# A change to a kernel

A Trainium2 kernel in Tile for eight cores. Each change is traced through the code before it is run; then its result is given, and at the end why.

## The inputs

From the reference program:

~~~python
kernel_name = 'mk_audio_tower_d1_tok_audfeat768_r4_b19ad9'
~~~

The reference program's inputs, by name, type and shape, before any split over the cores:

~~~text
x: bfloat16 [32, 125, 192]
L0_tok_w: bfloat16 [192, 1]
L0_tok_b: bfloat16 [1]
L0_attn_w_qkv: bfloat16 [576, 192]
L0_attn_b_qkv: bfloat16 [576]
L0_attn_w_proj: bfloat16 [192, 192]
L0_attn_b_proj: bfloat16 [192]
L0_attn_sw_qkv: bfloat16 [576]
L0_attn_sw_proj: bfloat16 [192]
L0_attn_s_a1: bfloat16 [1]
L0_attn_s_attn: bfloat16 [1]
L0_attn_s_a2: bfloat16 [1]
L0_attn_s_a3: bfloat16 [1]
L0_ffn_scale: bfloat16 [192]
L0_ffn_gate_w: bfloat16 [16, 192]
L0_ffn_gate_b: bfloat16 [16]
L0_ffn_w1: bfloat16 [16, 192, 384]
L0_ffn_b1: bfloat16 [16, 384]
L0_ffn_w2: bfloat16 [16, 192, 192]
L0_ffn_b2: bfloat16 [16, 192]
~~~

## The kernel

This version passes the check below. Parts that the changes do not touch are left out, as marked.

~~~python
import contextlib
import ml_dtypes
import numpy as np
import concourse.bass as bass
from concourse import mybir
BF = mybir.dt.bfloat16
F16 = mybir.dt.float16
F32 = mybir.dt.float32
I8 = mybir.dt.int8
I16 = mybir.dt.int16
U16 = mybir.dt.uint16
I32 = mybir.dt.int32
ALU = mybir.AluOpType
ACT = mybir.ActivationFunctionType
AX = mybir.AxisListType
NB, N, C, KEEP = 4, 125, 192, 88
H, DH = 12, 16
E, TOPK, INTER = 16, 4, 192
G, GB = 2, 2
T = GB * KEEP
HW = 96
NT = -(-GB * H * KEEP // 128)
N0 = 128
NP = (G * T - N0) // 2
TILES = [slice(0, N0), slice(N0, G * T, 2), slice(N0 + 1, G * T, 2)]
C0 = 0.35815147
QOFF = 192.0
ALPHA, LIMIT, EPS = 1.702, 7.0, 1e-5
SILU_CAP = ALPHA * LIMIT / (1.0 + float(np.exp(-ALPHA * LIMIT)))
def input_shard_spec():
    return {"x": (("core_a", "core_b", "hbm"), None, None)}
ORDER = [
    19, 17, 52, 18, 20, 33, 1, 34, 21, 54, 0, 53, 22, 55, 23, 35, 27, 10, 56, 11, 46, 45, 37, 57, 25, 39, 24, 12,
    26, 36, 3, 38, 15, 47, 58, 13, 16, 40, 50, 62, 41, 61, 14, 29, 42, 43, 48, 60, 51, 28, 59, 31, 4, 49, 5, 44,
    63, 2, 32, 8, 66, 94, 30, 64, 68, 9, 96, 6, 100, 65, 67, 71, 69, 81, 70, 72, 78, 79, 73, 84, 80, 76, 74, 77,
    82, 75, 83, 103, 86, 88, 7, 85, 104, 105, 91, 106, 90, 107, 109, 89, 108, 110, 87, 92, 119, 129, 130, 131,
    132, 133, 93, 111, 153, 113, 112, 134, 115, 135, 120, 114, 154, 117, 155, 193, 136, 116, 118, 156, 194, 97,
    157, 139, 195, 158, 196, 217, 137, 138, 95, 122, 159, 197, 218, 198, 219, 163, 160, 199, 203, 161, 140, 141,
    123, 220, 142, 98, 162, 101, 221, 99, 143, 124, 200, 144, 222, 201, 223, 202, 145, 146, 164, 165, 147, 224,
    166, 167, 168, 204, 148, 169, 205, 170, 206, 227, 225, 171, 149, 150, 207, 127, 208, 209, 226, 228, 172, 210,
    229, 173, 230, 174, 151, 175, 152, 121, 102, 211, 231, 177, 232, 178, 233, 212, 176, 234, 213, 125, 179, 214,
    215, 180, 235, 181, 236, 237, 182, 238, 128, 239, 183, 216, 241, 184, 185, 187, 242, 240, 186, 188, 189, 126,
    191, 190, 245, 267, 192, 244, 243, 268, 246, 269, 270, 248, 247, 250, 271, 321, 322, 323, 249, 325, 327, 272,
    273, 251, 252, 275, 253, 326, 254, 332, 276, 274, 334, 328, 336, 324, 333, 278, 338, 277, 255, 279, 280, 281,
    343, 314, 256, 335, 345, 257, 337, 347, 339, 282, 258, 344, 283, 284, 348, 346, 313, 349, 315, 354, 350, 259,
    355, 260, 356, 285, 286, 287, 288, 261, 262, 358, 289, 360, 365, 352, 359, 357, 290, 367, 361, 329, 263, 316,
    368, 291, 369, 264, 318, 292, 340, 370, 317, 366, 330, 294, 293, 319, 371, 376, 265, 372, 378, 296, 295, 266,
    351, 297, 380, 320, 377, 363, 298, 373, 300, 382, 379, 387, 299, 381, 383, 301, 362, 303, 341, 304, 389, 306,
    388, 331, 391, 302, 393, 392, 390, 305, 353, 385, 394, 398, 400, 402, 364, 307, 399, 374, 308, 309, 375, 404,
    409, 403, 411, 342, 405, 413, 310, 384, 311, 395, 396, 401, 410, 412, 415, 407, 312, 414, 453, 420, 422, 406,
    424, 386, 416, 421, 397, 423, 408, 425, 426, 431, 433, 427, 432, 454, 417, 435, 436, 437, 429, 418, 455, 438,
    442, 444, 446, 465, 428, 434, 458, 448, 457, 466, 456, 440, 449, 467, 468, 439, 469, 460, 419, 447, 470, 459,
    472, 445, 430, 443, 462, 441, 461, 451, 450, 473, 471, 452, 463, 474, 475, 476, 464, 477, 479, 480, 481, 482,
    483, 484, 478, 485,
]
OTHER = {1, 25, 27, 28, 32, 36, 38, 59, 62, 74, 77, 80, 83, 89, 93, 96, 97, 135, 149, 152, 153, 178, 180, 210, 216, 217, 223, 240, 242, 247, 248, 268, 331, 353, 364, 375, 397, 430, 441, 455, 457}
class Plan:
    GAP = {
        "VV": 0.13, "AA": 0.14, "PP": 0.05, "EE": 0.0, "VA": 0.14, "AV": 0.15, "AE": 0.17, "AP": 0.18,
        "EA": 0.2, "EV": 0.2, "VE": 0.2, "PV": 0.18, "VP": 0.17, "PE": 0.2, "PA": 0.18, "EP": 0.2,
    }
    BANKS = (3, 2, 1)
    def __init__(self):
        self.ops = []
        self.first_up = 1 << 30
        self.alts = {}
        self.res = []
    def add(self, eng, dur, deps, fn, ready=0.0, after=None, pool=None, reads=None, alt=None):
        if alt:
            self.alts[len(self.ops)] = alt
            if len(self.ops) in (OTHER or ()):
                eng, dur = alt
            letter, inner = eng, fn
            fn = lambda: inner(letter)
        self.ops.append((eng, dur, list(deps), fn, ready, after, pool, reads))
        return len(self.ops) - 1
    def times(self, order):
        ops = self.ops
        readers = {}
        for i, o in enumerate(ops):
            if o[7] is not None:
                readers.setdefault(o[7], []).append(i)
        free, start, end, last = {}, {}, {}, {}
        held = [[None] * n for n in self.BANKS]
        count = [0] * len(self.BANKS)
        for i in order:
            eng, dur, deps, _, ready, after, pool, reads = ops[i]
            t = max(ready, free.get(eng, 0.0))
            for d in deps:
                t = max(t, end[d] + self.GAP[ops[d][0] + eng])
            if after:
                t = max(t, end[after[0]] + after[1])
            if reads is not None:
                if reads in last and ops[last[reads]][0] != eng:
                    t = max(t, end[last[reads]] + self.GAP[ops[last[reads]][0] + eng])
                last[reads] = i
            if pool is not None:
                slot = count[pool] % self.BANKS[pool]
                count[pool] += 1
                if held[pool][slot] is not None:
                    for r in readers[held[pool][slot]]:
                        t = max(t, end[r] + self.GAP[ops[r][0] + eng])
                held[pool][slot] = i
            start[i], end[i] = t, t + dur
            free[eng] = t + dur
        return start, end
    def emit(self, filler, warm_from, dense_to, dense_from):
        order = ORDER or range(len(self.ops))
        start, end = self.times(order)
        pe, started = warm_from, False
        for i in order:
            if self.ops[i][0] == "E":
                t = start[i]
                if t > warm_from and not started:
                    for _ in range(int((t - max(pe, warm_from)) * (0.75 if t < dense_to else 0.6 if t < dense_from else 1.0) / 0.06)):
                        filler()
                pe = end[i]
                started = started or i == self.first_up
            self.ops[i][3]()
def kernel(tc, ins, outs):
    nc = tc.nc
    out = outs[0]
    x = ins["x"]
    V, S, P, PE = nc.vector, nc.scalar, nc.gpsimd, nc.tensor
    def const(name, arr, dt):
        np_dt = {BF: ml_dtypes.bfloat16, F32: np.float32}[dt]
        return nc.inline_tensor(np.ascontiguousarray(arr).astype(np_dt), name=name)
    negt = np.where(np.arange(N)[None, :] < np.arange(N)[:, None], -1e-30, 0.0)
    headmask = np.zeros((128, 6))
    for h in range(6):
        headmask[16 * h : 16 * h + 16, h] = 1
    linone = np.zeros((32, 2, E * INTER))
    linone[0, 1] = 1
    f32pack = np.zeros((128, 128 + N + 6))
    f32pack[:, :128] = np.eye(128)
    f32pack[:N, 128 : 128 + N] = negt
    f32pack[:, 128 + N :] = headmask
    d_f32 = const("c_f32", f32pack, F32)
    d_iota = const("c_iota", np.broadcast_to(np.arange(KEEP), (N, KEEP)), BF)
    d_ones = const("c_ones", np.ones((1, 4 * T)), BF)
    pad1 = np.zeros((32, T))
    pad1[0] = 1
    d_pad1 = const("c_pad1", pad1, BF)
    d_zero = const("c_zero", np.zeros((1, GB * 12 * HW)), BF)
    d_linone = const("c_linone", linone.reshape(32, -1), BF)
    with (
        tc.sbuf_pool(name="const", bufs=1) as cp,
        tc.sbuf_pool(name="work", bufs=1) as wpool,
        tc.sbuf_pool(name="moe", bufs=6) as mp,
        tc.psum_pool(name="ps0", bufs=3) as pp0,
        tc.psum_pool(name="ps1", bufs=2) as pp1,
        tc.psum_pool(name="hot", bufs=1) as hot_,
        tc.psum_pool(name="acc", bufs=1) as ap_,
    ):
        head = contextlib.ExitStack()
        hp = head.enter_context(tc.sbuf_pool(name="head", bufs=1))
        marks = {}
        def after(a, b):
            info = mybir.DependencyInfo(mybir.DependencyClass.NoSync, mybir.DependencyReason.DATA)
            tc.add_manual_dep(a.ins, b.ins.name, info, reason="issue order")
        flip = [0]
        def ps(shape, dt=F32, name="ps", g=None):
            if g is None:
                flip[0] ^= 1
                g = flip[0]
            return (pp0, pp1)[g].tile(shape, dt, name=name, tag="ps")
        plan = Plan()
        blk = contextlib.ExitStack()
        blk.enter_context(tc.block(schedule_with_timeline_sim=True))
        xs = cp.tile([N, NB, C], BF, name="xs")
        xnT = [cp.tile([HW + 1, 2, T], BF, name=f"xnT{g}") for g in range(G)]
        nc.sync.dma_start(xs[:], x.rearrange("b t c -> t b c"))
        col = lambda ap: ap.rearrange("(k p) -> p k", p=HW)
        pm = lambda ap: ap.rearrange("(p k) -> p k", p=HW)
        wtok = hp.tile([N, C], BF, name="wtok")
        nc.scalar.dma_start(wtok[:], ins["L0_tok_w"].rearrange("c o -> o c").broadcast_to([N, C]))
        cf = cp.tile([128, 128 + N + 6], F32, name="cf")
        nc.sync.dma_start(cf[:], d_f32[:])
        identf = cf[:, 0:128]
        negT = cf[0:N, 128 : 128 + N]
        hmask = cf[:, 128 + N :]
        fsc = cp.tile([HW, 2], BF, name="fsc")
        wrA = hp.tile([HW, 6, C], BF, name="wrA")
        wrB = hp.tile([HW, 2, C], BF, name="wrB")
        nc.sync.dma_start(wrA[:], ins["L0_attn_w_qkv"].rearrange("(p k) c -> p k c", p=HW))
        iota = hp.tile([N, KEEP], BF, name="iota")
        tokb = cp.tile([128, 1], BF, name="tokb")
        scal = cp.tile([128, 4], BF, name="scal")
        pcA = hp.tile([HW, 2, 6], BF, name="pcA")
        pcB = hp.tile([HW, 2, 2], BF, name="pcB")
        swq = cp.tile([HW, 4], BF, name="swq")
        rsc = hp.tile([KEEP, 2, C], BF, name="rsc")
        with nc.allow_non_contiguous_dma(reason="small parameter columns"):
            P.dma_start(tokb[:], ins["L0_tok_b"][None, :].broadcast_to([128, 1]))
            nc.scalar.dma_start(pcA[:, 0, :], pm(ins["L0_attn_sw_qkv"]))
            nc.scalar.dma_start(iota[:], d_iota[:])
            P.dma_start(pcA[:, 1, :], pm(ins["L0_attn_b_qkv"]))
            P.dma_start(scal[:, 0:1], ins["L0_attn_s_a1"][None, :].broadcast_to([128, 1]))
            P.dma_start(scal[:, 2:3], ins["L0_attn_s_a2"][None, :].broadcast_to([128, 1]))
            P.dma_start(scal[:, 1:2], ins["L0_attn_s_attn"][None, :].broadcast_to([128, 1]))
            P.dma_start(scal[:, 3:4], ins["L0_attn_s_a3"][None, :].broadcast_to([128, 1]))
            for g in range(G):
                nc.sync.dma_start(xnT[g][HW : HW + 1], d_ones[:, 0 : 2 * T].rearrange("o (z t) -> o z t", z=2))
            nc.sync.dma_start(swq[:], col(ins["L0_attn_sw_qkv"][0 : 2 * C]))
        nc.sync.dma_start(wrB[:], ins["L0_attn_w_proj"].rearrange("(p k) c -> p k c", p=HW))
        nc.sync.dma_start(rsc[:, 0, :], ins["L0_attn_sw_qkv"][None, 2 * C : 3 * C].broadcast_to([KEEP, C]))
        nc.sync.dma_start(rsc[:, 1, :], ins["L0_attn_sw_proj"][None, :].broadcast_to([KEEP, C]))
        with nc.allow_non_contiguous_dma(reason="small parameter columns"):
            nc.sync.dma_start(pcB[:, 0, :], pm(ins["L0_attn_sw_proj"]))
            nc.sync.dma_start(pcB[:, 1, :], pm(ins["L0_attn_b_proj"]))
        S.preload_act_table_set("natural_log_exp_and_others")
        Q = [cp.tile([HW, 2 * 1360], BF, name=f"Q{g}") for g in range(G)]
        VB = [cp.tile([KEEP, GB, 12 * HW], F16, name=f"VB{g}") for g in range(G)]
        ohp = [cp.tile([N, GB, 3 * KEEP], BF, name=f"ohp{g}") for g in range(G)]
        xlT = [cp.tile([HW, 2, T], BF, name=f"xlT{g}") for g in range(G)]
        oT = cp.tile([HW + 1, G, 2, T], BF, name="oT")
        tT = [[cp.tile([128, T], BF, name=f"tT{g}{z}") for z in range(2)] for g in range(G)]
        tL = [[cp.tile([HW, T], BF, name=f"tL{g}{z}") for z in range(2)] for g in range(G)]
        epst = cp.tile([128, 4], F32, name="epst")
        hz = cp.tile([128, 128], BF, name="hz")
        V.memset(hz[:], 0.0)
        V.memset(epst[:, 3:4], 128.0)
        V.memset(epst[:, 0:1], EPS)
        V.memset(epst[:, 1:2], 2.0**-40)
        V.memset(epst[:, 2:3], EPS * EPS)
        for g in range(G):
            V.memset(ohp[g][:, :, 0:KEEP], 0.0)
            V.memset(ohp[g][:, :, 2 * KEEP :], 0.0)
        for g in range(G):
            for c0, c1 in ((528, 672), (1200, 1360), (1888, 2032), (2560, 2624)):
                (V, P)[g].memset(Q[g][:, c0:c1], 0.0)
        acc = lambda name: ap_.tile([128, 2, 512], F32, name=name, tag="acc")
        hot = hot_.tile([128, 512], F32, name="hot")
        def heat(w, src, n, behind=None):
            for _ in range(n):
                i = PE.matmul(hot[:, 400 : 400 + src.shape[-1]], lhsT=w, rhs=src, start=True, stop=True)
                if behind is not None:
                    after(i, behind)
        add = plan.add
        def copy(e, dst, src):
            {"A": S.copy, "V": V.tensor_copy, "P": P.tensor_copy}[e](dst, src)
        def scaled(e, dst, src, scale):
            if e == "A":
                S.activation(dst, src, ACT.Copy, scale=scale)
            elif e == "V":
                V.tensor_scalar(dst, src, scale, None, ALU.mult)
            else:
                P.tensor_scalar(dst, src, scale, 1.0, ALU.mult, ALU.mult)
        def ts(*a):
            P.tensor_scalar(*a, ALU.mult, ALU.mult)
        VP = lambda e: V if e == "V" else P
        D = [{"hold": {}} for _ in range(G)]
        hs = cp.tile([KEEP, G, 2, C], BF, name="hs")
        sfb = cp.tile([128, 1], F32, name="sfb")
        i_sfb = add("V", 0.07, [], lambda: V.tensor_copy(sfb[:], tokb[:]), 12.5)
        def rank_tokens(g):
            h_ = D[g]["hold"]
            f = lambda name, shape, dt=F32: hp.tile(shape, dt, name=f"{name}{g}")
            sc, rank, tmp = f("sc", [N, GB]), f("rank", [N, GB]), f("tmp", [N, GB, C])
            ttr = [
                add(
                    "V",
                    0.33,
                    [i_sfb],
                    lambda i=i: V.tensor_tensor_reduce(
                        tmp[:, i, :], xs[:, g * GB + i, :], wtok[:], 1.0, sfb[0:N], ALU.mult, ALU.add, sc[:, i : i + 1]
                    ),
                    12.3,
                )
                for i in range(GB)
            ]
            hold = {}
            def tr():
                p = hold["p"] = ps([N, GB, N], F32, "scB", g=g)
                for i in range(GB):
                    PE.transpose(p[:, i, :], sc[:, i : i + 1].broadcast_to([N, N]), identf[0:N, 0:N])
            t = add("E", 0.44, ttr, tr, 12.8, pool=g)
            h_["oh"] = []
            for i in range(GB):
                r = add(
                    "V",
                    0.26,
                    [t],
                    lambda i=i: V.scalar_tensor_tensor(
                        tmp[:, i, 0:N], hold["p"][:, i, :], sc[:, i : i + 1], negT, ALU.subtract, ALU.is_gt, accum_out=rank[:, i : i + 1]
                    ),
                    reads=t,
                )
                h_["oh"].append(
                    add(
                        "V",
                        0.15,
                        [r],
                        lambda i=i: V.tensor_scalar(ohp[g][:, i, KEEP : 2 * KEEP], iota[:], rank[:, i : i + 1], None, ALU.is_equal),
                        13.6,
                    )
                )
        def norm1(g):
            h_ = D[g]["hold"]
            f = lambda name, shape, dt=F32: hp.tile(shape, dt, name=f"{name}{g}")
            st, mv, rstd, nb = f("st", [N, GB, 6]), f("mv", [N, GB, 2]), f("rstd", [N, GB]), f("nb", [N, GB])
            xnf, xh, xl = f("xnf", [N, GB, C]), f("xh", [N, GB, C], BF), f("xl", [N, GB, C], BF)
            ag = []
            for i in range(GB):
                b = add("V", 0.27, [], lambda i=i: V.bn_stats(st[:, i, :], xs[:, g * GB + i, :]), 11.95)
                ag.append(add("V", 0.07, [b], lambda i=i: V.bn_aggr(mv[:, i, :], st[:, i, :])))
            r = add("A", 0.19, ag, lambda: S.activation(rstd[:], mv[:, :, 1], ACT.Ln, bias=epst[0:N, 0:1]), 12.6)
            r = add("A", 0.1, [r], lambda: S.activation(rstd[:], rstd[:], ACT.Exp, scale=-0.5))
            n_ = add("V", 0.07, [r], lambda: V.scalar_tensor_tensor(nb[:], mv[:, :, 0], -1.0, rstd[:], ALU.mult, ALU.mult))
            hi, full = [], []
            def high(e, i):
                a = xs[:, g * GB + i, :]
                if e == "A":
                    S.activation(xh[:, i, :], a, ACT.Identity, bias=nb[:, i : i + 1], scale=rstd[:, i : i + 1])
                else:
                    V.tensor_scalar(xh[:, i, :], a, rstd[:, i : i + 1], nb[:, i : i + 1], ALU.mult, ALU.add)
            def whole(e, i):
                VP(e).tensor_scalar(
                    xnf[:, i, :], xs[:, g * GB + i, :], rstd[:, i : i + 1], nb[:, i : i + 1], ALU.mult, ALU.add
                )
# ... lines 321 to 327 left out
                def mm(src=src, hold=hold):
                    p = hold["p"] = ps([HW, 2, T], F32, "gx", g=g)
                    for z in range(2):
                        for i in range(GB):
                            PE.matmul(
                                p[:, z, i * KEEP : i * KEEP + KEEP],
                                lhsT=src[:, i, z * HW : z * HW + HW],
                                rhs=ohp[g][:, i, KEEP : 2 * KEEP],
                                start=True,
                                stop=True,
                            )
                m = add("E", 0.2, [*dep, *h_["oh"]], mm, pool=g)
                h_["x"].append(add("A", 0.39, [m], lambda e, dst=dst, hold=hold: copy(e, dst, hold["p"][:]), reads=m, alt=alt))
        wtq = [cp.tile([HW + 1, 3 * C], BF, name=f"wtq{z}") for z in range(2)]
        wtp = cp.tile([HW + 1, 2, C], BF, name="wtp")
        def quant(n, name, wr, pc, ready, deps, osc_):
            f = lambda nm, shape, dt=F32: hp.tile(shape, dt, name=f"{nm}{name}")
# ... lines 345 to 347 left out
            def inv():
                V.tensor_copy(swf[:], pc[:, 0, :])
                V.reciprocal(rsw[:], swf[:])
            r = add("V", 0.33, [], inv, ready[0])
            def bias(e):
                eng = VP(e)
                eng.tensor_tensor(bsw[:], pc[:, 1, :], rsw[:], ALU.mult)
                if osc_ is not None:
                    eng.tensor_scalar(bsw[:], bsw[:], osc_, 1.0, ALU.mult, ALU.mult)
                eng.tensor_copy(wi[:, :, 0, HW], bsw[:])
                eng.tensor_tensor(wi[:, :, 1, HW], bsw[:], wi[:, :, 0, HW], ALU.subtract)
            done = [add("P", 0.6, [r, *deps], bias, ready[1], alt=("V", 0.6))]
            for j in range(n // 2):
                def w8_(e, j=j):
                    for k in range(2):
                        scaled(e, w8[j][:, k, :], wr[:, 2 * j + k, :], rsw[:, 2 * j + k : 2 * j + k + 1])
# ... lines 364 to 380 left out
                def tr(z=z, hold=hold):
                    p = hold["p"] = ps([HW + 1, 6, HW], BF, "pw", g=z)
                    for j in range(6):
                        PE.transpose(p[:, j, :], wi[:, j, z, :], identb[0:HW, 0:HW])
# ... lines 385 to 390 left out
        def quant_proj():
            wi, done = quant(2, "p", wrB, pcB, (16.2, 16.5, 14.6), [i_sf], rs2[0:HW])
            hold = {}
            def tr():
                p = hold["p"] = ps([HW + 1, 2, 2, HW], BF, "pwp", g=1)
                for z in range(2):
                    for j in range(2):
                        PE.transpose(p[:, z, j, :], wi[:, j, z, :], identb[0:HW, 0:HW])
            t = add("E", 0.25, [*done, i_identb], tr, pool=1)
            dst = wtp[:].rearrange("c z (p k) -> c z p k", k=2)
            return add("A", 0.45, [t], lambda e: copy(e, dst, hold["p"][:].rearrange("c z k p -> c z p k")), reads=t, alt=("V", 0.47))
        for g in range(G):
            nc.sync.dma_start(VB[g][:], d_zero[:].bitcast(F16).rearrange("o (b c) -> o b c", b=GB).broadcast_to([KEEP, GB, 12 * HW]))
        identb = cp.tile([128, 128], BF, name="identb")
        identh = cp.tile([128, 128], F16, name="identh")
        i_identb = add("V", 0.13, [], lambda e: copy(e, identb[:], identf), 12.7, alt=("P", 0.25))
        i_identh = add("P", 0.25, [], lambda e: copy(e, identh[:], identf), 12.7, alt=("V", 0.13))
        sf = cp.tile([128, 4], F32, name="sf")
        rs = cp.tile([128, 4], F32, name="rs")
        s1, sa, s2, s3 = (sf[:, i : i + 1] for i in range(4))
        rs1, rsa, rs2, rs3 = (rs[:, i : i + 1] for i in range(4))
        dv = cp.tile([128, 28], F32, name="dv")
        iv = cp.tile([128, 3], I32, name="iv")
        cell = lambda i: dv[:, i : i + 1]
        scl = cp.tile([HW, 4], F32, name="scl")
        rsf = cp.tile([KEEP, 2, C], F32, name="rsf")
        n0I = cp.tile([128, 128], BF, name="n0I")
# ... lines 418 to 420 left out
        def scalars0():
            V.tensor_copy(sf[:], scal[:])
            V.reciprocal(rs[:], sf[:])
        def scalars1():
            ts(cell(1), rsa, 0.6931, 1.0)
            ts(cell(2), rsa, 0.96963238 / C0, 1.0)
            ts(cell(3), rsa, rsa, 1.0 / C0)
            ts(cell(0), s1, s1, 0.25)
            ts(cell(0), cell(0), rsa, 1.0)
            ts(cell(20), sa, 64.0, 1.0)
            ts(cell(19), s1, rs2, 0.5)
        def scalars2():
            V.tensor_copy(iv[:], dv[:, 1:4])
            V.tensor_copy(dv[:, 4:7], iv[:])
            V.tensor_tensor(cell(7), cell(1), cell(4), ALU.is_gt)
            V.tensor_tensor(dv[:, 8:10], dv[:, 2:4], dv[:, 5:7], ALU.is_lt)
            V.tensor_tensor(cell(10), cell(4), cell(7), ALU.add)
            V.tensor_tensor(dv[:, 11:13], dv[:, 5:7], dv[:, 8:10], ALU.subtract)
            V.reciprocal(cell(13), n0_)
# ... lines 440 to 463 left out
            def mm():
                pz = hold["p"] = ps([KEEP, 2, C], F32, "gh", g=g)
                for z in range(2):
                    for i in range(GB):
                        b = g * GB + i
                        o = KEEP * (1 - i) + z
                        PE.matmul(
                            pz[:, z, :], lhsT=ohp[g][:, i, o : o + 2 * KEEP - z : 2], rhs=xs[:, b, :], start=i == 0, stop=i == GB - 1
                        )
            i = plan.add("E", 0.39, [dep], mm, pool=g)
            D[g]["hold"]["hs"] = plan.add("A", 0.37, [i], lambda e: copy(e, hs[:, g], hold["p"][:]), reads=i, alt=("V", 0.47))
        gw = cp.tile([E, 2, HW + 1], BF, name="gw")
        fs1 = cp.tile([HW + 1, 2], F32, name="fs1")
        gwT = cp.tile([HW + 1, 2, E], BF, name="gwT")
        w1t = cp.tile([128, 2, 2, E * INTER], BF, name="w1t")
        w2 = cp.tile([128, 24, C], BF, name="w2")
        b2t = cp.tile([E, C], BF, name="b2t")
# ... lines 481 to 505 left out
        def gate_weights():
            i = add("P", 0.15, [], lambda: P.tensor_copy(fs1[0:HW], fsc[:]), 18.0)
            hold = {}
            def tr():
                p = hold["p"] = ps([HW + 1, 2, E], BF, "gT", g=0)
                for z in range(2):
                    PE.transpose(p[:, z, :], gw[:, z, :], identb[0:E, 0:E])
            t = add("E", 0.2, [i_identb], tr, 18.0, pool=0)
            return add(
                "V", 0.12, [i, t], lambda: V.tensor_copy(gwT[:], hold["p"][:]), reads=t
            )
        res0 = cp.tile([N0, C], BF, name="res0")
        res12 = cp.tile([NP, 2, C], BF, name="res12")
        base0 = cp.tile([N0, C], F32, name="base0")
        base12 = cp.tile([NP, 2, C], F32, name="base12")
        res = [res0[:], res12[:, 0, :], res12[:, 1, :]]
        baseT = [base0[:], base12[:, 0, :], base12[:, 1, :]]
        fwT = cp.tile([E, G * T], BF, name="fwT")
        fwD = [nc.dram_tensor(f"fwD{g}", [E, T], BF) for g in range(G)]
        base_ = [None] * G
        warm = cp.tile([128, 1], F32, name="warm")
        def wtile(g, shape, dt, name, tag=None):
            return wpool.tile(list(shape), dt, name=f"{name}_{g}", tag=f"{tag or name}_{g}")
        def qkv(g):
# ... lines 530 to 534 left out
                def mm(j=j, hold=hold):
                    p = hold["p"] = ps([HW, 2, T], F32, "pqk", g=g)
                    for zo in range(2):
                        c0 = j * C + zo * HW
                        ops_ = [(wtq[zi][:, c0 : c0 + HW], xnT[g][:, zi, :]) for zi in range(2)]
                        ops_ += [(wtq[zi][0:HW, c0 : c0 + HW], xlT[g][:, zi, :]) for zi in range(2)]
                        for k, (l, r) in enumerate(ops_):
                            PE.matmul(p[:, zo, :], lhsT=l, rhs=r, start=k == 0, stop=k == 3)
# ... lines 543 to 559 left out
            for h in range(6):
# ... lines 561 to 563 left out
                h_["qk"].append(
                    add(
# ... lines 566 to 568 left out
                        lambda e, dst=dst, h=h: scaled(e, dst, src, hmask[0:HW, h : h + 1]),
                        alt=("P", 0.52) if h % 2 else ("A", 0.48),
                    )
                )
        def scores(g):
# ... lines 574 to 584 left out
            for t0, n in ((0, 4), (4, 4), (8, 5), (13, 4)):
                hold = {}
                def mm(t0=t0, n=n, hold=hold):
                    pss = hold["p"] = ps([128, 5, KEEP], F32, "pss", g=g)
                    for k in range(n):
                        cl = contrib[t0 + k]
                        for ci, (l, r) in enumerate(cl):
                            PE.matmul(pss[:, k, :], lhsT=l, rhs=r, start=ci == 0, stop=ci == len(cl) - 1)
                def evict(t0=t0, n=n, hold=hold):
                    S.activation(t16[:, t0 : t0 + n, :], hold["p"][:, 0:n, :], ACT.Relu, bias=epst[:, 3:4], scale=cq)
                i = plan.add("E", 0.08 * n, last, mm, pool=g)
                last = [i]
                i = plan.add("A", 0.53 if n == 4 else 0.6, [i, i_dv1], evict, reads=i)
                D[g]["hold"]["t16"].append(i)
            D[g]["hold"]["pss"] = last[0]
# ... lines 600 to 610 left out
            d["e"] = tl("e", F16)
            d["zz"] = t16.bitcast(F16) if hasattr(t16, "bitcast") else t16[:].bitcast(F16)
            d["sm"] = tl("sm", F32, (128, NT))
            d["si4"] = tl("si4", F16, (128, NT, 4))
# ... lines 615 to 617 left out
            def mm():
                pv = hold["p"] = ps([KEEP, GB, C], F32, "pv", g=g)
                for i in range(GB):
                    c0 = i * KEEP
                    mm_ = [(xnT[g][:, zi, c0 : c0 + KEEP], wtq[zi][:, 2 * C : 3 * C]) for zi in range(2)]
                    mm_ += [(xlT[g][:, zi, c0 : c0 + KEEP], wtq[zi][0:HW, 2 * C : 3 * C]) for zi in range(2)]
                    for k, (l, r) in enumerate(mm_):
                        PE.matmul(pv[:, i, :], lhsT=l, rhs=r, start=k == 0, stop=k == 3)
            v8 = wtile(g, [KEEP, GB, C], I8, "v8")
            vb = VB[g]
            def spread():
                for zo in range(2):
                    blk = vb[:, :, zo * 576 : zo * 576 + 576]
                    src = v8[:, :, zo * HW : zo * HW + HW].rearrange("p b (h d) -> p b h d", d=16)
                    dst = blk[:, :, 0:560].rearrange("p b (h w) -> p b h w", w=112)[:, :, :, 0:16]
                    P.tensor_copy(dst, src[:, :, 0:5, :])
                    P.tensor_copy(blk[:, :, 560:576], src[:, :, 5, :])
# ... lines 635 to 642 left out
        def softmax(g, n0, n1, t_dep):
# ... lines 644 to 655 left out
            PT = h_["PT"]
            def chain(dep, *steps):
                for eng, dur, fn, *alt in steps:
                    dep = [plan.add(eng, dur, dep if isinstance(dep, list) else [dep], fn, alt=alt[0] if alt else None)]
                return dep[0]
            def to_q(e):
                if e == "A":
                    S.activation(q, xi, ACT.Identity, bias=qoff, scale=nrx0)
                else:
                    P.tensor_scalar(q, xi, nrx0, qoff, ALU.mult, ALU.add)
            c = chain(
                [*t_dep, i_dv],
                ("V", 0.25 * f, lambda e: VP(e).tensor_tensor(m1, t[:, :, 0:44], t[:, :, 44:88], ALU.max), ("P", 0.63 * f)),
                ("V", 0.16 * f, lambda: V.tensor_tensor(m2, m1[:, :, 0:22], m1[:, :, 22:44], ALU.max)),
                ("V", 0.25 * f, lambda: V.tensor_reduce(mx, m2, AX.X, ALU.max)),
                ("V", 0.1, lambda: V.tensor_scalar(mx4, mx[:, :, None].broadcast_to([128, n, 4]), 255.0, None, ALU.min)),
                ("V", 0.43 * f, lambda e: VP(e).tensor_tensor(v4(xi), v4(t), b4(mx4), ALU.subtract), ("P", 1.5 * f)),
                ("V", 0.31 * f, lambda: V.tensor_scalar(xi, xi, negL, 0.0, ALU.max, ALU.min)),
                ("A", 0.87 * f, to_q, ("P", 0.88 * f)),
            )
            def rem():
                pr = hold2["r"] = acc("pr")
                for k in range(2):
                    cs = slice(k * half, k * half + half)
                    PE.matmul(pr[:, k, 0:half], lhsT=identb[:], rhs=flat(xi)[:, cs], start=True, stop=False)
                    PE.matmul(pr[:, k, 0:half], lhsT=n0I[:], rhs=flat(q)[:, cs], start=False, stop=True)
            def square():
                S.activation(
                    flat(d["y2"]).rearrange("p (k c) -> p k c", k=2), hold2["r"][:, :, 0:half], ACT.Square, bias=bh, scale=ks
                )
            c2 = plan.add("E", 0.65 * f, [c, i_identb], rem, pool=2)
            c2 = plan.add("A", 0.83 * f, [c2], square, reads=c2)
            c2 = plan.add("P", 0.81 * f, [c2], lambda e: (V if e == "V" else P).tensor_scalar(d["zz"], d["y2"], 1.0, cc, ALU.mult, ALU.add), alt=("V", 0.5 * f))
            c3 = plan.add("P", 0.74 * f, [c], lambda e: (V if e == "V" else P).tensor_scalar(pb, q, -128.0, 16256.0 + 128.0 * QOFF, ALU.mult, ALU.add), alt=("V", 0.25 * f))
            c = plan.add("V", 0.44 * f, [c2, c3], lambda e_: VP(e_).tensor_tensor(e, d["zz"], pb.bitcast(BF), ALU.mult), alt=("P", 1.5 * f))
            c = chain(
# ... lines 692 to 708 left out
            for t0 in range(0, n, 8):
                m = min(8, n - t0)
                hold = {}
                def tr(t0=t0, m=m, hold=hold):
                    pt = hold["pt"] = ps([KEEP, 8, 128], F16, "pt", g=g)
                    for k in range(m):
                        PE.transpose(pt[:, k, :], pb[:, t0 + k, :].bitcast(F16), identh[:])
                def cp_(e, t0=t0, m=m, hold=hold):
                    dst = PT[:, (n0 + t0) * 128 : (n0 + t0 + m) * 128].rearrange("p (n c) -> p n c", c=128)
                    copy(e, dst, hold["pt"][:, 0:m, :])
                i = plan.add("E", 0.066 * m, [c, i_identh], tr, pool=g)
                outs_.append(plan.add("V", 0.6 if m == 8 else 0.13, [i], cp_, reads=i, alt=("A", 0.9 if m == 8 else 0.17)))
            h_.setdefault("ptdone", []).extend(outs_)
            h_.setdefault("expdone", []).append(cx)
        def mix(g):
# ... lines 724 to 733 left out
            def av():
                po = h_["po"] = ps([HW, 2, T], F32, "po", g=g)
                for i in range(GB):
                    for h in range(12):
                        r0 = i * 1056 + h * 88
                        PE.matmul(
                            po[:, h // 6, KEEP * i : KEEP * i + KEEP],
                            lhsT=vb[:, i, h * HW : h * HW + HW],
                            rhs=PT[:, r0 : r0 + 88],
                            start=h % 6 == 0,
                            stop=h % 6 == 5,
                        )
            def proj():
                pj = h_["pj"] = ps([KEEP, 2, C], F32, "pj", g=g)
                for z in range(2):
                    for zi in range(2):
                        PE.matmul(
                            pj[:, z, :], lhsT=oT[:, g, zi, z::2], rhs=wtp[:, zi, :], start=zi == 0, stop=zi == 1
                        )
            A = plan.add
# ... lines 754 to 762 left out
                j.append(A("V", 0.08, [b_], lambda k=k: V.bn_aggr(mv2[:, k, :], st2[:, k, :])))
            h_["stat"] = j
        def rstd_act(g):
            h_ = D[g]["hold"]
            tsc, r1, _, _ = (h_["sm2"][:, k, :] for k in range(4))
            var = h_["mv2"][:, :, 1]
            i = plan.add("A", 0.19, h_["stat"], lambda: S.activation(tsc, var, ACT.Ln, scale=1.0 + EPS, bias=epst[0:KEEP, 2:3]))
            i = plan.add("A", 0.12, [i], lambda: S.activation(tsc, tsc, ACT.Exp, scale=-0.5))
            j = plan.add("A", 0.19, h_["stat"], lambda: S.activation(r1, var, ACT.Ln, bias=epst[0:KEEP, 0:1]))
            j = plan.add("A", 0.12, [j], lambda: S.activation(r1, r1, ACT.Exp, scale=-0.5))
            h_["tsc"], h_["r1"] = i, j
        def rstd_newton(g):
            h_ = D[g]["hold"]
            var = h_["mv2"][:, :, 1]
            vv = wtile(g, [KEEP, 2, 2], F32, "vv")
            ri = wtile(g, [KEEP, 2, 2], I32, "ri")
            nw = wtile(g, [KEEP, 2, 2], F32, "nw")
            rr = h_["sm2"][:, 0:2, :]
            A = lambda deps, fn: plan.add("V", 0.07, deps, fn)
            i0 = A(h_["stat"], lambda: V.tensor_scalar(vv[:, 0, :], var, 1.0 + EPS, EPS * EPS, ALU.mult, ALU.add))
            i = A(h_["stat"], lambda: V.tensor_scalar(vv[:, 1, :], var, EPS, None, ALU.add))
            i = A([i0, i], lambda: V.tensor_scalar(ri[:], vv[:].bitcast(I32), 1, None, ALU.logical_shift_right))
            i = A([i], lambda: V.tensor_scalar(rr.bitcast(I32), ri[:], -1.0, float(0x5F3759DF), ALU.mult, ALU.add))
            for _ in range(3):
                i = A([i], lambda: V.scalar_tensor_tensor(nw[:], rr, -0.5, rr, ALU.mult, ALU.mult))
                i = A([i], lambda: V.tensor_tensor(nw[:], nw[:], vv[:], ALU.mult))
                i = A([i], lambda: V.scalar_tensor_tensor(rr, nw[:], 1.5, rr, ALU.add, ALU.mult))
            h_["tsc"] = h_["r1"] = i
        def norm(g, table=()):
            h_ = D[g]["hold"]
            tsc = h_["sm2"][:, 0, :]
            tn, h1, mv2 = h_["tn"], h_["h1"], h_["mv2"]
            n_ = [
                plan.add(
                    "V",
                    0.29,
                    [h_["tsc"]],
                    lambda i=i: V.tensor_scalar(tn[:, i, :], h1[:, i, :], mv2[:, i, 0:1], tsc[:, i : i + 1], ALU.subtract, ALU.mult),
                )
                for i in range(2)
            ]
            def tr():
                ptr = h_["ptr"] = ps([HW, 2, T], F32, "ptr", g=g)
                for i in range(2):
                    for z in range(2):
                        PE.transpose(ptr[:, z, i::2], tn[:, i, z * HW : z * HW + HW], identf[0:KEEP, 0:KEEP])
            i = plan.add("E", 0.4, [*n_, i_gate], tr, after=(n_[1], 0.3), pool=g)
            h_["tT"] = []
            h_["tT"].append(
                plan.add("V", 0.31, [i, *table], lambda e: scaled(e, tT[g][0][0:HW, :], h_["ptr"][:, 0, :], fs1[0:HW, 0:1]), reads=i, alt=("A", 0.3))
            )
            h_["tT"].append(plan.add("V", 0.31, [i], lambda e: scaled(e, tT[g][1][0:HW, :], h_["ptr"][:, 1, :], fs1[0:HW, 1:2]), reads=i, alt=("A", 0.3)))
            h_["tL"] = [
                plan.add(
                    "V",
                    0.29,
                    [i, h_["tT"][z]],
                    lambda z=z: V.scalar_tensor_tensor(
                        tL[g][z][:], h_["ptr"][:, z, :], fs1[0:HW, z : z + 1], tT[g][z][0:HW, :], ALU.mult, ALU.subtract
                    ),
                    reads=i,
                )
                for z in range(2)
            ]
        def base(g):
            h_ = D[g]["hold"]
            _, r1, o1, mr = (h_["sm2"][:, k, :] for k in range(4))
            bs = base_[g] = wtile(g, [KEEP, 2, C], F32, "base")
            i = plan.add("P", 0.15, [h_["r1"]], lambda: P.tensor_scalar(o1, r1, 1.0, 1.0, ALU.add, ALU.mult))
            j = plan.add("P", 0.15, [h_["r1"]], lambda: P.tensor_tensor(mr, h_["mv2"][:, :, 0], r1, ALU.mult))
            def half(z):
                P.tensor_scalar(bs[:, z, :], h_["h1"][:, z, :], o1[:, z : z + 1], mr[:, z : z + 1], ALU.mult, ALU.subtract)
                if g == 0:
                    nc.sync.dma_start(base0[z:N0:2, :], bs[0 : N0 // 2, z, :])
                if z == 1:
                    if g == 0:
                        nc.sync.dma_start(base12[0 : KEEP - N0 // 2], bs[N0 // 2 : KEEP])
                    else:
                        nc.sync.dma_start(base12[KEEP - N0 // 2 : NP], bs[:])
            z0 = plan.add("P", 1.0, [i, j], lambda: half(0))
            h_["base"] = plan.add("P", 1.0, [z0], lambda: half(1))
        def gating(g):
            h_ = D[g]["hold"]
            def logits():
                pg = h_["pg"] = hot[0:KEEP, 2 * E * g : 2 * E * g + 2 * E].rearrange("p (z e) -> p z e", z=2)
                for i in range(2):
                    mm_ = [(tT[g][z][0 : HW + 1, i::2], gwT[:, z, :]) for z in range(2)]
                    mm_ += [(tL[g][z][:, i::2], gwT[0:HW, z, :]) for z in range(2)]
                    for k, (l, r) in enumerate(mm_):
                        PE.matmul(pg[:, i, :], lhsT=l, rhs=r, start=k == 0, stop=k == 3)
            w_ = lambda name, shape=(KEEP, 2, E), dt=F32: wtile(g, shape, dt, name)
            gsb, m8, ge, gm, th, gs_, fw = (
                w_("gsb"), w_("m8", (KEEP, 2, 8)), w_("ge"), w_("gm"), w_("th"), w_("gs_", (KEEP, 2)), w_("fw", dt=BF)
            )
            bc = lambda ap: ap.broadcast_to([KEEP, 2, E])
            A = plan.add
            i = A("E", 0.32, [*h_["tT"], *h_["tL"]], logits)
            i = A("V", 0.1, [i], lambda: V.tensor_copy(gsb[:], h_["pg"]))
            h_["pg_free"] = i
            m_ = [A("V", 0.08, [i], lambda k=k: V.max(m8[:, k, :], gsb[:, k, :])) for k in range(2)]
            i = A("V", 0.1, m_, lambda: V.tensor_tensor(ge[:], gsb[:], bc(m8[:, :, 0:1]), ALU.subtract))
            j = A("V", 0.1, m_, lambda: V.tensor_tensor(gm[:], gsb[:], bc(m8[:, :, 3:4]), ALU.is_ge))
            i = A("A", 0.12, [i, *h_.get("table", [])], lambda: S.activation(th[:], ge[:], ACT.Tanh, scale=0.5))
            k = A("V", 0.1, [i], lambda: V.tensor_scalar(ge[:], th[:], -1.0, 1.0, ALU.mult, ALU.add))
            j = A("V", 0.1, [i, j], lambda: V.scalar_tensor_tensor(gm[:], th[:], 1.0, gm[:], ALU.add, ALU.mult))
            k = A("V", 0.27, [k], lambda: V.reciprocal(ge[:], ge[:]))
            k = A("V", 0.1, [k, j], lambda: V.tensor_tensor(ge[:], ge[:], gm[:], ALU.mult))
            j = A("V", 0.1, [k], lambda: V.tensor_reduce(gs_[:], ge[:], AX.X, ALU.add))
            j = A("V", 0.08, [j], lambda: V.reciprocal(gs_[:], gs_[:]))
            j = A("V", 0.1, [j, k], lambda: V.tensor_tensor(fw[:], ge[:], bc(gs_[:, :, None]), ALU.mult))
            def flip_():
                pfw = h_["pfw"] = hot[0:E, 64 + 96 * g : 64 + 96 * g + KEEP].bitcast(BF)
                for i in range(2):
                    PE.transpose(pfw[:, KEEP * i : KEEP * i + KEEP], fw[:, i, :], identb[0:KEEP, 0:KEEP])
            def spread():
                V.tensor_copy(
                    fwT[:, g * T : g * T + T].rearrange("e (q i) -> e i q", i=2), h_["pfw"].rearrange("e (i q) -> e i q", i=2)
                )
                nc.sync.dma_start(fwD[g][:].rearrange("(o m) t -> m o t", o=2), fwT[:, g * T : g * T + T])
                for jj in range(6):
                    r, m0 = jj // 2, 4 * (jj % 2)
                    dst = later()["Wt"][g][:, 4 * jj : 4 * jj + 4, :]
                    for o in range(2):
                        src = fwD[g][8 * o + m0 : 8 * o + m0 + 4, :][None]
                        if r == 1:
                            nc.sync.dma_start(dst[64 * o : 64 * o + 64], src.broadcast_to([64, 4, T]))
                        elif r == 2 * o:
                            nc.sync.dma_start(dst, src.broadcast_to([128, 4, T]))
            i = A("E", 0.2, [j], flip_, after=(j, 0.4))
            h_["fwT"] = A("V", 0.16, [i], spread)
        col_ = lambda p: 3 * (p % 8) + p // 8
        l_free, up_last = [], []
        def up(g, jj):
            h_ = D[g]["hold"]
            lh = {}
            sl_ = lambda: later()["SL"][:, 4 * jj : 4 * jj + 4, g * T : g * T + T]
            acts = []
            for k2 in range(2):
                for lin in range(2):
                    hold = {}
                    def mm(k2=k2, lin=lin, hold=hold):
                        dst = hold["p"] = ps([128, 2, T], F32, ("pgl", "pln")[lin], g=k2)
                        for k in range(2):
                            j = col_(4 * jj + 2 * k2 + k)
                            for z in range(2):
                                PE.matmul(
                                    dst[:, k, :],
                                    lhsT=w1t[:, z, lin, 128 * j : 128 * j + 128],
                                    rhs=tT[g][z][:],
                                    start=z == 0,
                                    stop=z == 1,
                                )
                    def ev_(k2=k2, lin=lin, hold=hold):
                        l = lh.get("l")
                        if l is None:
                            l = lh["l"] = mp.tile([128, 4, T], BF, name="l")
                        if lin:
                            S.copy(l[:, 2 * k2 : 2 * k2 + 2, :], hold["p"][:])
                        else:
                            S.activation(sl_()[:, 2 * k2 : 2 * k2 + 2, :], hold["p"][:], ACT.Silu, scale=ALPHA)
                    i = plan.add("E", 0.36, [*h_["tT"], *up_last], mm, pool=k2)
                    up_last[:] = [i]
                    plan.first_up = min(plan.first_up, i)
                    i = plan.add("A", 0.345, [i, *(l_free[-6:-5] if lin else [])], ev_, reads=i)
                    acts.append(i)
            i = plan.add("V", 0.25, acts, lambda: V.tensor_scalar(lh["l"][:], lh["l"][:], LIMIT + 1.0, 1.0 - LIMIT, ALU.min, ALU.max))
            j = plan.add("V", 0.25, acts, lambda: V.tensor_scalar(sl_(), sl_(), SILU_CAP, 1.0 / ALPHA, ALU.min, ALU.mult))
            h_[jj] = [
                plan.add("V", 0.44, [i, j], lambda e: (V if e == "V" else P).tensor_tensor(sl_(), sl_(), lh["l"][:], ALU.mult), alt=("P", 1.5))
            ]
            l_free.extend(h_[jj])
        def route_w(g, jj, w_lat):
            h_ = D[g]["hold"]
            hh = lambda: L["SL"][:, 4 * jj : 4 * jj + 4, g * T : g * T + T]
            h_["w", jj] = plan.add(
                "V",
                0.44,
                h_[jj],
                lambda e: (V if e == "V" else P).tensor_tensor(hh(), hh(), L["Wt"][g][:, 4 * jj : 4 * jj + 4, :], ALU.mult),
                after=(h_["fwT"], w_lat),
                alt=("P", 1.5),
            )
        yb, y_at = {}, {}
        def down(k, jj, deps):
            n = (N0, NP, NP)[k]
            def mm():
                if jj == 0:
                    yb[k] = acc("y")[0:n, 0, 0:C] if k == 0 else ps([n, C], F32, f"y{k}", g=k % 2)[:]
                    PE.matmul(yb[k], lhsT=fwT[:, TILES[k]], rhs=b2t[:], start=True, stop=False)
                for p in range(4 * jj, 4 * jj + 4):
                    PE.matmul(yb[k], lhsT=L["SL"][:, p, TILES[k]], rhs=w2[:, col_(p), :], start=False, stop=p == 23)
            i = plan.add("E", 0.54 if jj == 0 else 0.43, deps, mm, pool=(2, 1, 0)[k] if jj == 0 else None)
            if jj == 0:
                y_at[k] = i
            if jj == 5:
                plan.res.append(plan.add("V", 0.27, [i, D[0]["hold"]["base"], D[1]["hold"]["base"]], lambda: V.tensor_tensor(res[k], baseT[k], yb[k], ALU.add), reads=y_at[k]))
            return i
        def exchange(k):
            with tc.collective(replica_groups=[list(range(8))], shared_outs=[ev[k]], sems=1, stream=f"tile{k}") as ccx:
                (recv,) = ccx.sems
                ccx.remote_dma_broadcast_einops(ev[k], res[k], remote_sem=recv, repeat="R p f -> S p R f")
                ccx.wait_inc(recv, 16, acquire=[ev[k]])
        def store(first):
            ov = out.rearrange("(r b) t c -> r (b t) c", b=NB)
            if first:
                dst, src = ov[:, 0:N0].rearrange("r p c -> p r c"), ev0[:]
            else:
                dst = ov[:, N0 : G * T].rearrange("r (p z) c -> p r (z c)", z=2)
                src = ev12[:].rearrange("p r z c -> p r (z c)")
            issued = [eng.dma_start(dst[:, r0 : r0 + 4], src[:, r0 : r0 + 4]) for r0, eng in ((0, nc.sync), (4, nc.scalar))]
            if not first:
                for a_, b_ in zip(issued, marks["store"]):
                    after(a_, b_)
            marks["store"] = issued
        moe_weights()
        rank_tokens(0)
        norm1(0)
        i_wtq = quant_qkv()
        rank_tokens(1)
        norm1(1)
        qkv(0)
        qkv(1)
        i_wtp = quant_proj()
        i_gate = gate_weights()
        late, L = contextlib.ExitStack(), {}
        def later():
            if not L:
                head.close()
                lp = late.enter_context(tc.sbuf_pool(name="late", bufs=1, reuse_waits="tile"))
                L["Wt"] = [lp.tile([128, 24, T], BF, name=f"Wt{g}") for g in range(G)]
                L["SL"] = lp.tile([128, 24, G * T], BF, name="SL")
                L["ev0"] = lp.tile([N0, 8, C], BF, name="ev0")
                L["ev12"] = lp.tile([NP, 8, 2, C], BF, name="ev12")
            return L
        h0, h1_ = D[0]["hold"], D[1]["hold"]
        scores(0)
        scores(1)
        i = values(0, h0["pss"])
        gather_h(0, i)
        i = values(1, h1_["pss"])
        gather_h(1, i)
        softmax(0, 0, 8, h0["t16"][0:2])
        softmax(0, 8, NT, h0["t16"][2:4])
        mix(0)
        rstd_act(0)
        softmax(1, 0, 8, h1_["t16"][0:2])
        softmax(1, 8, NT, h1_["t16"][2:4])
        table = plan.add(
            "A",
            1.4,
            [h0["r1"], h0["tsc"], *h1_["expdone"]],
            lambda: S.activation(warm[0:KEEP], epst[0:KEEP, 0:1], ACT.Silu),
        )
        h0["table"] = h1_["table"] = [table]
        norm(0, [table])
        gating(0)
        mix(1)
        rstd_newton(1)
        norm(1, [table])
        gating(1)
        base(0)
        base(1)
        for g in range(G):
            for jj in range(6):
                up(g, jj)
        lat = (3.7, 4.2, 4.9, 5.6, 6.2, 6.7)
        for g in range(G):
            for jj in range(6):
                route_w(g, jj, lat[jj])
        last = []
        for k in range(len(TILES)):
            gs = (0,), (0, 1), (1,)
            for jj in range(6):
                last = [down(k, jj, [*last, *(D[g]["hold"]["w", jj] for g in gs[k])])]
        with tc.manual_schedule(
            engines={mybir.EngineType.PE, mybir.EngineType.DVE, mybir.EngineType.Activation, mybir.EngineType.Pool}
        ):
            plan.emit(lambda: heat(hz[:, 0:128], hz[:, 0:112], 1), 9.2, 22.0, 40.0)
        blk.close()
        ev0, ev12 = L["ev0"], L["ev12"]
        ev = [ev0[:], ev12[:, :, 0, :], ev12[:, :, 1, :]]
        for k in range(len(TILES)):
            exchange(k)
        store(True)
        store(False)
        late.close()
~~~

## The check

Each version is built for the chip and then run in the instruction-level simulator with its race detector on. The run must end, and the outputs must be finite and agree with the reference within bounds. A version can fail by a data race, a semaphore race, a deadlock, NaN or inf, wrong values, a read of memory that it has not written, or a refusal by the build. The simulator fills memory that was never written with NaN and refuses most reads of bytes that still belong to an earlier tile. Tile gives a tile its slot at its first write; tiles of one tag take their slots in the order in which the code first writes them, while other ready work may be reordered; a deadlock over slots is found when the kernel is built.

## Change 1, to the kernel above

~~~diff
--- before.py
+++ after.py
@@ -3,6 +3,7 @@
 import numpy as np
 import concourse.bass as bass
 from concourse import mybir
+from concourse.libnrt import PhysicalAddress, get_dma_mask_from_physical, logical_to_physical_core_id
 BF = mybir.dt.bfloat16
 F16 = mybir.dt.float16
 F32 = mybir.dt.float32
@@ -960,8 +961,18 @@
         def exchange(k):
             with tc.collective(replica_groups=[list(range(8))], shared_outs=[ev[k]], sems=1, stream=f"tile{k}") as ccx:
                 (recv,) = ccx.sems
-                ccx.remote_dma_broadcast_einops(ev[k], res[k], remote_sem=recv, repeat="R p f -> S p R f")
-                ccx.wait_inc(recv, 16, acquire=[ev[k]])
+                for arm in tc.SwitchCoreId([mybir.EngineType.Pool], n=256):
+                    rank = arm.logical % 8
+                    phys = [
+                        logical_to_physical_core_id(arm.logical - rank + r, arm.node_id_4 & 1, trn_type="TRN2") for r in range(8)
+                    ]
+                    root = PhysicalAddress.from_phys(phys[0])
+                    masks = [get_dma_mask_from_physical(p_, phys[0]) for p_ in phys]
+                    ccx.remote_dma(
+                        ev[k][:, rank, :], res[k], remote_sem=recv, pid=root.pnc, routing_id=root.rid, dma_engine_mask=masks[rank]
+                    )
+                    if rank == 0:
+                        ccx.wait_inc(recv, sum(bin(m).count("1") for m in masks), acquire=[ev[k]])
         def store(first):
             ov = out.rearrange("(r b) t c -> r (b t) c", b=NB)
             if first:
~~~

### Trace

**Step 1. The diff in order.**
- Hunk 1 imports `PhysicalAddress`, `get_dma_mask_from_physical` and `logical_to_physical_core_id`. No buffer is touched.
- Hunk 2 removes `ccx.remote_dma_broadcast_einops(ev[k], res[k], remote_sem=recv, repeat="R p f -> S p R f")` and the unconditional `ccx.wait_inc(recv, 16, acquire=[ev[k]])`.
- Hunk 2 adds a Pool switch with 256 arms. Each arm computes `rank`, eight physical ids, `root` and `masks`, and issues one `ccx.remote_dma` from `res[k]` to `ev[k][:, rank, :]`. The wait on `recv` stands under `if rank == 0`.
- Tiles touched: `ev0`, `ev12`, `res0`, `res12`. Semaphore touched: `recv`, one per collective, three collectives. No PSUM bank or pool tag changes.

**Step 2. Shapes and indices.** `ev = [ev0[:], ev12[:, :, 0, :], ev12[:, :, 1, :]]`. `ev0` is `[128, 8, 192]`, and `NP = (2*176 - 128)//2 = 112`, so both other views are `[112, 8, 192]`.
- Rank 0: `ev[0][:, 0, :]` is `[128, 192]`, as is `res0[:]`.
- Rank 3, k=1: `ev12[:, 3, 0, :]` is `[112, 192]`, as is `res12[:, 0, :]`.
- Rank 7, k=2: `ev12[:, 7, 1, :]` is `[112, 192]`, and index 7 is the last of 8.

Every index is in range and both sides are bf16, so no cast is asked for. Partitions come from dim 0 on both sides, as the SBUF rule requires. `res[k]` and `ev[k]` are in SBUF, which a DMA can reach.

**Step 3. Where does each arm send?** For logical core 0, `rank = 0` and `phys` holds cores 0..7. For core 3, `rank = 3` and `arm.logical - rank + r` again gives 0..7. For core 7 the same list results. For core 10, `rank = 2` and the list is 8..15. So each group of eight agrees on its list, and `root = PhysicalAddress.from_phys(phys[0])` is the group's rank 0 in every arm. `pid=root.pnc` and `routing_id=root.rid` do not vary with the sender. Eight transfers per k leave, and all eight land on rank 0, in slots 0..7.

**Step 4. The root's semaphore.** The question is whether the new target count can be met, or met early. Sender r uses `masks[r]`, and the root waits for the sum of set bits over all eight masks.
- If each engine in a mask posts one increment after its own data, the sum is exactly the total, and the wait passes only when all eight transfers have landed.
- The removed line waited for 16, that is 2 for each of eight senders, and agrees if each mask has two bits. The mask helper's values are not printed.

The Trainium skill's DMA page ("Why a DMA increments its semaphore by 16 and not by 1") says that only the full count means that all data has landed. The full count is what the new code asks for. Nothing printed makes it wrong, and each k has its own collective and its own `recv`.

**Step 5. The sources.** `res[k]` is written by `V.tensor_tensor(res[k], baseT[k], yb[k], ALU.add)` inside `plan.emit`, before `exchange(k)` is traced. The remote DMA reads the same tile that the broadcast read, so the dependency is tracked on `res[k]`. Ranks 1..7 overwrite `res[k]` at no later point, so the missing wait there does not endanger the source.

**Step 6. The destination on rank 0.** Eight senders write eight disjoint slots of 384 bytes per partition. No two writers touch the same bytes. The peers' permission to write stays with `tc.collective(... shared_outs=[ev[k]] ...)`, which still encloses the transfers. `acquire=[ev[k]]` then orders the root's store behind the arrivals. Rank 0 has no visible fault.

**Step 7. The destination on ranks 1..7.** The question is who writes `ev0` and `ev12` on rank 1. The writers named in the printed kernel were the three broadcasts, whose pattern `"R p f -> S p R f"` delivered every rank's piece to every core. After the change:
- rank 1's own arm writes `ev[k][:, 1, :]` on the root, not on itself;
- the arms of ranks 0 and 2..7 also address the root;
- no memset and no local copy into either tile exists: the tiles are created in `later()` and next named at `ev0, ev12 = L["ev0"], L["ev12"]`.

So on rank 1 all 8*192*2 = 3072 bytes per partition of `ev0` stay unwritten, as do the 6144 bytes of `ev12` on its 112 partitions. A middle rank such as 4 and the last rank 7 are in the same state.

**Step 8. Does anything on ranks 1..7 read them?** `store(True)` and `store(False)` stand outside every arm and every rank test. `store(True)` issues `eng.dma_start(dst[:, r0 : r0 + 4], src[:, r0 : r0 + 4])` for r0 = 0 on sync and r0 = 4 on scalar, with `src = ev0[:]`. `store(False)` does the same with `src = ev12[:].rearrange("p r z c -> p r (z c)")`. All four DMAs run on all eight cores. On ranks 1..7 they copy bytes that the tile's owner never received into `out`. No line limits the stores to rank 0 or forwards the root's gathered tensor.

**Step 9. What those bytes hold.** The `late` pool is opened after `head.close()`, so its space may overlap closed head tiles. `Wt` and `SL` take 2*24*176*2 + 24*352*2 = 33,792 bytes before `ev0`. The head total includes tiles in omitted lines of quant, so whether `ev0` lies over old head bytes or over untouched bytes cannot be settled. Old bytes are refused as another tile's; untouched ones are never-written memory filled with NaN. Both are the same illegal read.

**Step 10. Could ranks 1..7 hang or race first?** They skip the wait, so they have nothing to block on at `recv`, and no increment reaches their `recv`. No remote write arrives in their `ev`, so no data race with the store arises there. The skipped wait merely lets the store run sooner. The root's wait depends only on eight sends, each of which its sender issues unconditionally.

**Step 11. Weighing.** Addressing, shapes and the root's count show no fault. The read of `ev0` and `ev12` on seven of eight cores happens on every schedule, with no printed writer for those bytes. It comes before any comparison of outputs. The nearest alternative is the same fault reported as NaN in `out`; a pass would need the idle ranks' reads and outputs to go unexamined. The forecast is a failure by reading unwritten gather tiles in `store` on ranks 1..7.

Verdict before the run: it reads memory that it has not written, or goes out of bounds (chance of passing: 10 in 100).

### Result

The version read memory that it had not written, or went out of bounds.

~~~text
concourse.bass_interp.WorkerFailure: Worker process crashed during simulation: 2 (exit code 1), 3 (exit code 1), 4 (exit code 1), 5 (exit code 1), 6 (exit code 1), 7 (exit code 1)
Worker 2 raised RuntimeError: Attempt to read data for sbuf tensor ev0_1137 (id: 169) accessed memory that's uninitialized
(The other workers' errors are in this exception's `raised`, and on stderr.)
~~~

## Trying a fix

Steps 7 and 8 found this fault: worker 2's uninitialized read of `ev0_1137` is `store(True)` on a core that nobody sends to. The repair must send each rank's piece to all eight cores and make every rank wait, for `ev12` too.

~~~diff
--- before.py
+++ after.py
@@ -967,11 +967,16 @@
                         logical_to_physical_core_id(arm.logical - rank + r, arm.node_id_4 & 1, trn_type="TRN2") for r in range(8)
                     ]
-                    root = PhysicalAddress.from_phys(phys[0])
-                    masks = [get_dma_mask_from_physical(p_, phys[0]) for p_ in phys]
-                    ccx.remote_dma(
-                        ev[k][:, rank, :], res[k], remote_sem=recv, pid=root.pnc, routing_id=root.rid, dma_engine_mask=masks[rank]
-                    )
-                    if rank == 0:
-                        ccx.wait_inc(recv, sum(bin(m).count("1") for m in masks), acquire=[ev[k]])
+                    masks = [get_dma_mask_from_physical(p_, phys[rank]) for p_ in phys]
+                    for p_ in phys:
+                        peer = PhysicalAddress.from_phys(p_)
+                        ccx.remote_dma(
+                            ev[k][:, rank, :],
+                            res[k],
+                            remote_sem=recv,
+                            pid=peer.pnc,
+                            routing_id=peer.rid,
+                            dma_engine_mask=get_dma_mask_from_physical(phys[rank], p_),
+                        )
+                    ccx.wait_inc(recv, sum(bin(m).count("1") for m in masks), acquire=[ev[k]])
         def store(first):
             ov = out.rearrange("(r b) t c -> r (b t) c", b=NB)
~~~

Each core now receives eight disjoint slots per k and waits for the set bits of the eight masks addressed to it, so both stores read written bytes. The new risks are the helper's values for destinations other than rank 0, one increment per mask bit, and eight sends in each of 256 arms. Rank 0's wait was not shown to complete in the failing run, so a count fault may still be hidden; a pass is likelier. Chance of passing: 68 in 100.

The patched version was refused by the build.

~~~text
(TensorTensor: I-683)Source Kernel "test_kernel:timed_kernel"File "kernel.py",line 669 [ERROR] [NCC_EBIR039] Integer operation max with dtype int16 not supported on Pool engine - This operation/dtype combination is not supported on Pool engine. Bitwise ops (and, or, xor, not) are only supported on DVE for 32-bit integers. abs_value_int is a unary op and not valid for TensorTensor.
~~~

### A second try, on top of the first

The first try's run reports no unwritten read; the build refuses another instruction, so the message neither confirms nor refutes the new sends. `TensorTensor` I-683 at line 669 is an int16 `max` on Pool. Counting from the omitted lines 644 to 655, plus one import, line 669 is the `m1` step of `softmax`: its alternative `("P", 0.63 * f)`, chosen through `OTHER`, makes `VP(e)` Pool. The passing kernel prints that step too; the message does not show why the refusal appears only now. A repair has to put this maximum on Vector, where `m2` already runs one. Dropping the alternative leaves `OTHER` and `ORDER` intact. The `xi` subtraction reads the same `t` and has the same kind of alternative, so it moves too.

~~~diff
--- before.py
+++ after.py
@@ -667,9 +667,9 @@
             c = chain(
                 [*t_dep, i_dv],
-                ("V", 0.25 * f, lambda e: VP(e).tensor_tensor(m1, t[:, :, 0:44], t[:, :, 44:88], ALU.max), ("P", 0.63 * f)),
+                ("V", 0.25 * f, lambda: V.tensor_tensor(m1, t[:, :, 0:44], t[:, :, 44:88], ALU.max)),
                 ("V", 0.16 * f, lambda: V.tensor_tensor(m2, m1[:, :, 0:22], m1[:, :, 22:44], ALU.max)),
                 ("V", 0.25 * f, lambda: V.tensor_reduce(mx, m2, AX.X, ALU.max)),
                 ("V", 0.1, lambda: V.tensor_scalar(mx4, mx[:, :, None].broadcast_to([128, n, 4]), 255.0, None, ALU.min)),
-                ("V", 0.43 * f, lambda e: VP(e).tensor_tensor(v4(xi), v4(t), b4(mx4), ALU.subtract), ("P", 1.5 * f)),
+                ("V", 0.43 * f, lambda: V.tensor_tensor(v4(xi), v4(t), b4(mx4), ALU.subtract)),
                 ("V", 0.31 * f, lambda: V.tensor_scalar(xi, xi, negL, 0.0, ALU.max, ALU.min)),
                 ("A", 0.87 * f, to_q, ("P", 0.88 * f)),
~~~

No alternative remains that can place these two steps on Pool, so the refused instruction is gone. Operation numbers and emission order stay the same, no tile grows, and only the filler count from `times` can shift. The main risk is a fault that this refusal hid: another Pool operation in the omitted lines, or the engine masks and counts of the eight sends. Since the passing kernel carried the same step, something else may have stopped the build. Chance of passing: 50 in 100.

The patched version passed the check.

The run confirms that the patched version, not run on a chip, passes with eight sends per core for each k and a count announced on every rank; `wait_inc` itself holds no engine, and the stores, which read `ev`, wait for that count. It cures the missing writes, but gives up the gather to one root and the Pool alternatives of two steps. No run tested either of those two edits alone: the move of the `xi` subtraction, whose int16 type was a guess at left-out lines, is not shown to be needed, and why the refusal appeared only then stays open.

## Why change 1 failed

The deciding rule comes from the message and the check's text: the SBUF bytes that a store's DMA reads must be written on the core that runs the store. Before the change, `repeat="R p f -> S p R f"` pushed every core's piece to every core, 2 increments per sender and 16 in all.

The second rule comes from the build's message: an integer maximum on int16 in a `TensorTensor` is not supported on Pool.

A chip would be harmed too (not run): by the code, seven cores would copy leftover SBUF bytes into `out`. The first message lists workers 2 to 7 but not worker 8; the printed text does not explain that.

The trace in hindsight. The forecast was right, and steps 7 and 8 decided it. Step 10 is false in "nothing to block on at `recv`" and "no increment reaches their `recv`": the join pads their arms up to the root's total, and the store after it waits for that padded count. The conclusion stands, since padding brings no data. Step 9 left open stale or untouched bytes because of left-out lines; the message says uninitialized. Step 4 assumed one increment per mask bit; the failing run does not test it, while the patched version, which counts the same way for every destination, passes. No step foresaw the refusal of the int16 maximum on Pool, in a line that the change does not touch.

To carry over. When a broadcast is replaced by sends to one root, check on every other core who writes the gathered tile before the reads of it that this core still runs.
